# A change to a kernel

A Trainium2 kernel in raw Bass. Each change is traced through the code before it is run; then its result is given, and at the end why.

## The inputs

From the reference program:

~~~python
kernel_name = 'mk_adaln_d1_jaxref_r8_4649f5'
~~~

The reference program's inputs, by name, type and shape:

~~~text
L0_attn_x: float32 [4, 512, 256]
L0_attn_attn_norm_w: float32 [256]
L0_attn_ffn_norm_w: float32 [256]
L0_attn_w_qkv: float32 [768, 256]
L0_attn_w_o: float32 [256, 256]
L0_attn_w_up: float32 [1024, 256]
L0_attn_w_down: float32 [256, 512]
L0_ffn_Wg: float32 [704, 256]
L0_ffn_Wu: float32 [704, 256]
L0_ffn_Wd: float32 [256, 704]
L0_ffn_Wr: float32 [8, 256]
L0_ffn_Ag: float32 [8, 16, 256]
L0_ffn_Bg: float32 [8, 704, 16]
L0_ffn_Au: float32 [8, 16, 256]
L0_ffn_Bu: float32 [8, 704, 16]
L0_ffn_Ad: float32 [8, 16, 704]
L0_ffn_Bd: float32 [8, 256, 16]
L0_c: float32 [4, 256]
L0_wmod: float32 [256, 1536]
~~~

## The kernel

This version passes the check below. Parts that the changes do not touch are left out, as marked.

~~~python
from contextlib import ExitStack
import numpy as np
import concourse.bass as bass
from concourse import mybir
ALU = mybir.AluOpType
ACT = mybir.ActivationFunctionType
F32 = mybir.dt.float32
F32R = mybir.dt.float32r
BF16 = mybir.dt.bfloat16
AX_X = mybir.AxisListType.X
P = 128
B, S, D = 4, 512, 256
KT = D // P
HEADS, HD = 32, 8
BLOCK = S // 4
INTER = 512
MT = INTER // P
DFF = 704
E, R = 8, 16
EPS = 1e-5
SCALE = float(HD) ** -0.5
LORA_SCALE = 2.0
MASKED = -1e30
GH = 4
HALF = HEADS // 2
GQ = HALF // GH
BLOCKS = S // BLOCK
UNITS = 2 * BLOCKS
PARTS = 3
MROW = PARTS * 32
KS = MROW + GH
FF_TILES = [(m * P, min(P, DFF - m * P)) for m in range(-(-DFF // P))]
FT = len(FF_TILES)
VARIANTS = 3
SPLIT_WIDTHS = [("qk", KT * 2 * D), ("v", KT * D), ("up", KT * 2 * INTER), ("ag", KT * E * R),
                ("au", KT * E * R), ("wg", KT * DFF), ("wu", KT * DFF), ("bg", DFF), ("bu", DFF),
                ("wd", FT * D), ("ad", FT * E * R)]
PLAIN_WIDTHS = [("o", KT * D), ("down", MT * D), ("bd", D), ("r", KT * E)]
CONST_WIDTHS = [("cos", S), ("sin", S), ("ident", P), ("mean", P), ("swap", P), ("head", GH), ("before", E * E), ("one", 1)]
def layout(widths):
    places, at = {}, 0
    for name, width in widths:
        places[name] = (at, width)
        at += width
    return places, at
SPLIT, SPLIT_COLS = layout(SPLIT_WIDTHS)
PLAIN, PLAIN_COLS = layout(PLAIN_WIDTHS)
CONST, CONST_COLS = layout(CONST_WIDTHS)
CHUNK_WIDTHS = [KT * 3 * D] + 4 * [4 * S]
CHUNK_WIDTHS += [SPLIT_COLS - sum(CHUNK_WIDTHS)]
CHUNKS = [(sum(CHUNK_WIDTHS[:c]), width) for c, width in enumerate(CHUNK_WIDTHS)]
EARLY_CHUNKS = 3
def ff_steps():
    steps = [(0, 0), (1, 0), (0, 1), (0, 2)]
    for m in range(1, FT):
        steps += [(m, 1)] + ([(m + 1, 0)] if m + 1 < FT else []) + [(m, 2)]
    return steps
FF_STEPS = ff_steps()
FF_USED = [VARIANTS * m + v + 1 for m, v in FF_STEPS]
class Signal:
    def __init__(self, sem, per_row, before=0):
        self.sem, self.per_row, self.before = sem, per_row, before
    def count(self, row, k, ahead=0):
        return row * self.per_row + (self.before + k + ahead * self.per_row)
class Norm:
    def __init__(self, signals, std, rstd, where):
        (self.sum_ready, self.mean_ready, self.centred, self.sq_ready, self.square_mean, self.std_ready,
         self.rstd_ready, self.rstd_spread, self.scaled, self.shifted, self.rms_normed, self.n_hi_ready,
         self.n_lo_ready) = signals
        self.std, self.rstd, self.where = std, rstd, where
def adaln_kernel(nc, x, smalls, wmod, wsplit, wplain, consts, masks, out):
    with ExitStack() as ctx:
        def sb(name, shape, dt=F32):
            return ctx.enter_context(nc.sbuf_tensor(name, shape, dt))
        def signal(name, per_row, before=0):
            return Signal(ctx.enter_context(nc.semaphore(name)), per_row, before)
        w_hi = sb("w_hi", [P, SPLIT_COLS], F32R)
        w_lo = sb("w_lo", [P, SPLIT_COLS], F32R)
        w_plain = sb("w_plain", [P, PLAIN_COLS])
        const = sb("const", [P, CONST_COLS])
        mask = sb("mask", [P, 3, P], BF16)
        small = sb("small", [P, 2 * KT + KT * B])
        act_c = sb("act_c", [P, KT * B])
        mod_all = sb("mod_all", [P, 6 * KT, B])
# ... lines 85 to 95 left out
        with nc.sbuf_tensor("tile_f", [P, 16, S], F32) as tile_f:
# ... lines 97 to 102 left out
        rank = sb("rank", [P, S // P, E])
        pick = sb("pick", [P, 2, S // P, E])
        eps_col = sb("eps_col", [P, 1])
        pool_mark = sb("pool_mark", [P, 1])
        bank = ctx.enter_context(nc.psum_tensor("bank", [P, 8, S], F32))
        def hi_lo(name):
            at, width = SPLIT[name]
            return w_hi[:, at:at + width], w_lo[:, at:at + width]
        def plain(name):
            at, width = PLAIN[name]
            return w_plain[:, at:at + width]
        def con(name):
            at, width = CONST[name]
            return const[:, at:at + width]
# ... lines 117 to 126 left out
        silu_out = [arena[:, 2 + i, :] for i in range(2)]
        pair_tmp = [arena[:, 6 + i, :] for i in range(2)]
# ... lines 129 to 134 left out
        stages = [region.rearrange("p a s -> p (a s)") for region in (
            tile_f[:, 8:12, :], tile_f[:, 12:16, :], tile_f[:, 0:4, :], arena[:, 6:10, :], arena[:, 0:4, :],
            tile_f[:, 6:8, :])]
# ... lines 138 to 142 left out
        ff_hl = [(arena_r[:, 8 + 2 * i, :], arena_r[:, 9 + 2 * i, :]) for i in range(4)]
# ... lines 144 to 147 left out
        mask_loaded = signal("mask_loaded", 0)
        plain_loaded = signal("plain_loaded", 0)
        chunk_loaded = [signal(f"chunk_loaded{i}", 0) for i in range(len(CHUNKS))]
        ones_set = signal("ones_set", 0)
        chunk_hi = signal("chunk_hi", 0)
        chunk_lo = signal("chunk_lo", 0)
        cond_ready = signal("cond_ready", 0)
        mod_ready = signal("mod_ready", 0)
        mod_steps = signal("mod_steps", 0)
        zeroed = signal("zeroed", 0)
        mod_row = signal("mod_row", 1)
        front, rest = [Norm(
            [signal(f"{name}_{what}", per_row) for what, per_row in (
# ... lines 161 to 215 left out
        ff_prod = signal("ff_prod", FT * VARIANTS)
# ... lines 217 to 232 left out
        def slot(fill):
            at = (2, 4, 0)[slot_of[fill]]
            return bank[:, at:at + 2, :]
        def up_bank(m, part):
            return (3, 5, 0, 3)[m] + part
        def mod_ps(where):
            return bank[:, where, 0:6 * KT * B].rearrange("p (c b) -> p c b", b=B)
        def diagonal(flat, first):
            step = P + HD
            whole = flat[:, first:first + 7 * step + HD]
            return bass.AP(whole.tensor, whole.offset, [whole.ap[0], [step, 8], [1, HD]])
        def half_stacked(engine, row, half, ahead):
            for i in (2 * half, 2 * half + 1):
                engine.wait_ge(stacked[i].sem, stacked[i].count(row, PARTS * GQ * 16, ahead))
        def stack_tile(engine, row, i, ahead):
# ... lines 248 to 251 left out
                nc.gpsimd.tensor_tensor(pool_mark[:], con("one"), con("one"), ALU.mult)
            hi, lo = rope_hl[i]
            dest = k_st if is_k else q_st
            for part, src in enumerate((hi, lo, hi) if is_k else (hi, hi, lo)):
                for gq in range(GQ):
                    engine.dma_start(dest[32 * part:32 * part + 32, half * GQ + gq, :].bitcast(F32),
                                     src[32 * gq:32 * gq + 32, :].bitcast(F32)).then_inc(stacked[i].sem, 16)
        block = ctx.enter_context(nc.Block())
        @block.sync
        def _(sp):
            def load_chunk(c):
                at, width = CHUNKS[c]
                sp.dma_start(stages[c][:, 0:width], wsplit[:, at:at + width]).then_inc(chunk_loaded[c].sem, 16)
            sp.dma_start(h_next[:], x[0]).then_inc(x_loaded.sem, 16)
            sp.dma_start(small[:], smalls).then_inc(small_loaded.sem, 16)
            sp.dma_start(const[:], consts).then_inc(const_loaded.sem, 16)
            sp.dma_start(wm, wmod).then_inc(wmod_loaded.sem, 16)
            for c in (0, 1, 2, 5):
                load_chunk(c)
            sp.dma_start(mask[:], masks).then_inc(mask_loaded.sem, 16)
            sp.wait_ge(mod_ready.sem, 2)
            load_chunk(3)
            sp.dma_start(w_plain[:], wplain).then_inc(plain_loaded.sem, 16)
            sp.wait_ge(front.n_lo_ready.sem, KT)
            load_chunk(4)
            def load(to, row, loaded):
                sp.dma_start(to, x[bass.ds(row, 1)].rearrange("b p t s -> p (b t) s")).then_inc(loaded.sem, 16)
            def stack(row, ahead):
                for i in range(3):
                    stack_tile(sp, row, i, ahead)
            def row_steps(row, last):
                if not last:
                    sp.wait_ge(h_moved.sem, h_moved.count(row, 1))
                    load(h_next[:], row + 1, x_loaded)
                sp.wait_ge(out_ready.sem, out_ready.count(row, 0))
                half_stacked(sp, row, 1, 0)
                load(x_res, row, res_loaded)
                if not last:
                    stack(row, 1)
                sp.wait_ge(out_ready.sem, out_ready.count(row, 1))
                sp.dma_start(out[bass.ds(row, 1)].rearrange("b p t s -> p (b t) s"), out_tiles)\
                    .then_inc(stored.sem, 16)
            stack(0, 0)
            with sp.Fori(0, B - 1) as row:
                row_steps(row, False)
            row_steps(B - 1, True)
            sp.wait_ge(stored.sem, stored.count(B - 1, 16))
        @block.gpsimd
        def _(pool):
            def tile_sums(norm, src):
                nc.gpsimd.tensor_tensor(tile_sum, src[:, 0, :], src[:, 1, :], ALU.add).then_inc(norm.sum_ready.sem, 1)
            def square_sums(norm, row, n, ahead):
                pool.wait_ge(norm.sq_ready.sem, norm.sq_ready.count(row, n + 1, ahead))
                tile_sums(norm, sq)
            def rope_cos(row, i, ahead):
                pool.wait_ge(qk_copied.sem, qk_copied.count(row, i + 1, ahead))
                if i:
                    pool.wait_ge(rope_done.sem, rope_done.count(row, i, ahead))
                nc.gpsimd.tensor_tensor(q_cos, qk_sb[:, i % 2, :], con("cos"), ALU.mult).then_inc(cos_done.sem, 1)
            def spread_keys(row, u, ahead):
                blk, half = u % BLOCKS, u // BLOCKS
# ... lines 313 to 339 left out
            def first_units(row, ahead):
                pool.wait_ge(rope_lo.sem, rope_lo.count(row, 4, ahead))
                for u in range(2):
                    spread_keys(row, u, ahead)
                spread_values(row, 0, ahead)
            def row_steps(row, last):
                for u in range(UNITS):
                    if 2 <= u + 1 < UNITS:
                        spread_keys(row, u + 1, 0)
                    if u:
                        spread_values(row, u, 0)
                    if u == 1 and not last:
                        pool.wait_ge(x_loaded.sem, x_loaded.count(row, 16, 1))
                        pool.wait_ge(out_ready.sem, out_ready.count(row, 0))
                        tile_sums(front, h_next)
                    if u in (4, 7) and not last:
                        square_sums(front, row, 0 if u == 4 else 1, 1)
                square_sums(rest, row, 0, 0)
                pool.wait_ge(x2_ready.sem, x2_ready.count(row, KT))
                tile_sums(rest, h)
                if not last:
                    rope_cos(row, 0, 1)
                square_sums(rest, row, 1, 0)
                if not last:
                    for i in range(1, 4):
                        rope_cos(row, i, 1)
                    stack_tile(nc.gpsimd, row, 3, 1)
                    first_units(row, 1)
            pool.wait_ge(x_loaded.sem, 16)
            tile_sums(front, h_next)
            pool.wait_ge(front.sum_ready.sem, 1)
            nc.gpsimd.memset(k_st[MROW:P, :, :].bitcast(F32), 1.0).then_inc(ones_set.sem, 1)
            pool.wait_ge(ones_set.sem, 1)
            nc.gpsimd.memset(v_ex[:], 0.0).then_inc(ones_set.sem, 1)
            pool.wait_ge(ones_set.sem, 2)
            for a in range(2):
                flat = v_ex[:, 8 * a:8 * a + 8, :].rearrange("p j c -> p (j c)")
                nc.gpsimd.memset(diagonal(flat, P // 2), 1.0).then_inc(ones_set.sem, 1)
            for n in range(2):
                square_sums(front, 0, n, 0)
            pool.wait_ge(chunk_lo.sem, EARLY_CHUNKS)
            for i in range(4):
                rope_cos(0, i, 0)
            stack_tile(nc.gpsimd, 0, 3, 0)
            pool.wait_ge(ones_set.sem, 4)
            pool.wait_ge(chunk_lo.sem, len(CHUNKS))
            first_units(0, 0)
            with pool.Fori(0, B - 1) as row:
# ... lines 388 to 390 left out
        def _(act):
            act.wait_ge(small_loaded.sem, 16)
            nc.scalar.activation(act_c[:], small[:, 2 * KT:], ACT.Silu).then_inc(cond_ready.sem, 1)
            def chunk_highs(chunks):
                for c in chunks:
                    at, width = CHUNKS[c]
                    act.wait_ge(chunk_loaded[c].sem, 16)
                    nc.scalar.copy(w_hi[:, at:at + width], stages[c][:, 0:width]).then_inc(chunk_hi.sem, 1)
            def squares(norm, n, src):
                for t in range(KT):
                    last = nc.scalar.activation(sq[:, t, :], src[:, t, :], ACT.Square)
                last.then_inc(norm.sq_ready.sem, 1)
            def deviation(norm, row, n, ahead):
                act.wait_ge(norm.square_mean.sem, norm.square_mean.count(row, n + 1, ahead))
                nc.scalar.activation(norm.std[:], bank[:, norm.where, 0:S // P], ACT.Sqrt, bias=eps_col[:])\
                    .then_inc(norm.std_ready.sem, 1)
            def shift(norm, row, ahead, to, src, columns):
                for t in range(KT):
                    act.wait_ge(norm.scaled.sem, norm.scaled.count(row, t + 1, ahead))
                    last = nc.scalar.activation(to[:, t, :], src[:, t, :], ACT.Identity, bias=columns[:, t:t + 1])
                last.then_inc(norm.shifted.sem, 1)
                act.wait_ge(norm.shifted.sem, norm.shifted.count(row, 1, ahead))
            def front_squares(row, n, ahead):
                if n == 0:
                    act.wait_ge(front.centred.sem, front.centred.count(row, 1, ahead))
                else:
                    shift(front, row, ahead, h_next, h_next, front_mod[:, 0:KT])
                squares(front, n, h_next)
            def copy_qk(row, i, ahead):
                act.wait_ge(qk_proj.sem, qk_proj.count(row, i + 1, ahead))
                if i >= 2:
                    act.wait_ge(swapped.sem, swapped.count(row, i - 1, ahead))
                    act.wait_ge(cos_done.sem, cos_done.count(row, i - 1, ahead))
                nc.scalar.copy(qk_sb[:, i % 2, :], bank[:, 3 + i % 2, :]).then_inc(qk_copied.sem, 1)
            def rope_high(row, i, ahead):
                act.wait_ge(rope_done.sem, rope_done.count(row, i + 1, ahead))
                nc.scalar.copy(rope_hl[i][0], roped[:, i % 2, :]).then_inc(rope_hi.sem, 1)
            def copy_v(row, i, ahead):
                act.wait_ge(v_proj.sem, v_proj.count(row, i + 1, ahead))
                nc.scalar.copy(arena[:, 4 + i, :], bank[:, 7 if i == 0 else 1, :]).then_inc(v_copied.sem, 1)
            def rms_highs(norm, row, ahead):
                for t in range(KT):
                    act.wait_ge(norm.rms_normed.sem, norm.rms_normed.count(row, t + 1, ahead))
                    nc.scalar.copy(n_hi[:, t, :], xc[:, t, :]).then_inc(norm.n_hi_ready.sem, 1)
            def second_norm_highs():
                for t in range(KT):
                    nc.scalar.copy(n_hi[:, t, :], xc[:, t, :]).then_inc(rest.n_hi_ready.sem, 1)
            def front_projections(row, ahead):
                rms_highs(front, row, ahead)
                copy_qk(row, 0, ahead)
                if ahead:
                    nc.scalar.preload_act_table(ACT.Sqrt)
                    act.wait_ge(rest.centred.sem, rest.centred.count(row, 1))
                    squares(rest, 1, xc)
                copy_qk(row, 1, ahead)
                rope_high(row, 0, ahead)
                copy_qk(row, 2, ahead)
                rope_high(row, 1, ahead)
                if ahead:
                    deviation(rest, row, 1, 0)
                copy_qk(row, 3, ahead)
                rope_high(row, 2, ahead)
                if ahead:
                    act.wait_ge(x2_ready.sem, x2_ready.count(row, KT))
                copy_v(row, 0, ahead)
                if ahead:
                    shift(rest, row, 0, xc, xc, mod[:, 3 * KT:4 * KT])
                    act.wait_ge(v_proj.sem, v_proj.count(row, 2, ahead))
                    second_norm_highs()
                rope_high(row, 3, ahead)
                copy_v(row, 1, ahead)
            def max_to_rows(row, u):
                blk, half = u % BLOCKS, u // BLOCKS
                act.wait_ge(max_t.sem, max_t.count(row, u + 1))
                src = slot(("t", u))[MROW:KS, 0, :].rearrange("p (g s) -> p g s", s=P)
                nc.scalar.copy(q_st[MROW:KS, half * GQ:(half + 1) * GQ, blk * P:(blk + 1) * P], src)\
                    .then_inc(max_rows.sem, 1)
            def row_steps(row, last):
# ... lines 469 to 516 left out
                def gate_silu(n):
                    m, v = FF_STEPS[n]
                    width = FF_TILES[m][1]
                    act.wait_ge(gu_ready.sem, gu_ready.count(row, n + 1))
                    if n >= 2:
                        act.wait_ge(ff_prod.sem, ff_prod.count(row, n - 1))
                    nc.scalar.activation(silu_out[n % 2][0:width], bank[0:width, 2 + 2 * (m % 2), :], ACT.Silu)\
                        .then_inc(ff_silu.sem, 1)
                def product_high(j):
                    width = FF_TILES[FF_STEPS[j][0]][1]
                    act.wait_ge(ff_prod.sem, ff_prod.count(row, j + 1))
                    if j >= 4:
                        act.wait_ge(ff_used.sem, ff_used.count(row, FF_USED[j - 4]))
                    else:
                        if j == 1:
                            act.wait_ge(lora_lo.sem, lora_lo.count(row, 4))
                        if j % 2 == 0 and not last:
                            half_stacked(act, row, j // 2, 1)
                    nc.scalar.copy(ff_hl[j % 4][0][0:width], pair_tmp[j % 2][0:width]).then_inc(ff_hi.sem, 1)
                def copy_pick(kind):
                    act.wait_ge(pick_t.sem, pick_t.count(row, kind + 1))
                    nc.scalar.copy(picks_t[kind], bank[:, 6 + kind % 2, :]).then_inc(pick_copied.sem, 1)
                gate_silu(0)
                act.wait_ge(rest.n_lo_ready.sem, rest.n_lo_ready.count(row, 2 * KT))
                copy_pick(0)
                copy_pick(1)
                for i in range(4):
# ... lines 544 to 548 left out
                    act.wait_ge(lora_in.sem, lora_in.count(row, i + 1))
                    nc.scalar.copy(lora_hl[i][0], lora_tmp[i]).then_inc(lora_hi.sem, 1)
                gate_silu(1)
                for n in range(2, len(FF_STEPS)):
# ... lines 553 to 561 left out
            deviation(front, 0, 0, 0)
            chunk_highs(range(EARLY_CHUNKS))
            front_squares(0, 1, 0)
            deviation(front, 0, 1, 0)
            front_projections(0, 0)
            chunk_highs(range(EARLY_CHUNKS, len(CHUNKS)))
            with act.Fori(0, B - 1) as row:
                row_steps(row, False)
            row_steps(B - 1, True)
        @block.vector
        def _(dve):
            nc.vector.memset(eps_col[:], EPS).then_inc(zeroed.sem, 1)
            nc.vector.memset(l_max[:], 0.0).then_inc(stored.sem, 16)
            nc.vector.memset(mod[:], 0.0).then_inc(out_ready.sem, 1)
            def front_columns():
                dve.wait_ge(mod_ready.sem, 1)
                cols = slice(0, 2 * KT)
                nc.vector.tensor_copy(mod_all[:, cols, :], mod_ps(0)[:, cols, :]).then_inc(mod_steps.sem, 1)
                dve.wait_ge(mod_steps.sem, 1)
                part = mod_all[:, KT:2 * KT, :]
                nc.vector.tensor_scalar(part, part, 1.0, None, ALU.add).then_inc(mod_steps.sem, 1)
                dve.wait_ge(mod_steps.sem, 2)
            def other_columns():
                dve.wait_ge(mod_ready.sem, 2)
                cols = slice(2 * KT, 6 * KT)
                nc.vector.tensor_copy(mod_all[:, cols, :], mod_ps(2)[:, cols, :]).then_inc(mod_steps.sem, 1)
                dve.wait_ge(mod_steps.sem, 3)
                part = mod_all[:, 4 * KT:5 * KT, :]
                nc.vector.tensor_scalar(part, part, 1.0, None, ALU.add).then_inc(mod_steps.sem, 1)
                for n, c in enumerate((2, 5)):
                    part = mod_all[:, c * KT:(c + 1) * KT, :]
                    sign = gate_tmp[:, n * KT * B:(n + 1) * KT * B].rearrange("p (t b) -> p t b", b=B)
                    nc.vector.tensor_scalar(sign, part, 0.0, 2.0, ALU.is_ge, ALU.mult).then_inc(mod_steps.sem, 1)
                    dve.wait_ge(mod_steps.sem, 5 + 4 * n)
                    nc.vector.scalar_tensor_tensor(part, part, -1.0, part, ALU.mult, ALU.max).then_inc(mod_steps.sem, 1)
                    dve.wait_ge(mod_steps.sem, 6 + 4 * n)
                    nc.vector.tensor_scalar(part, part, 0.25, None, ALU.max).then_inc(mod_steps.sem, 1)
                    dve.wait_ge(mod_steps.sem, 7 + 4 * n)
                    nc.vector.scalar_tensor_tensor(part, sign, -1.0, part, ALU.add, ALU.mult).then_inc(mod_steps.sem, 1)
                dve.wait_ge(mod_steps.sem, 12)
            def chunk_lows(chunks):
                for c in chunks:
                    at, width = CHUNKS[c]
                    dve.wait_ge(chunk_hi.sem, c + 1)
                    nc.vector.tensor_tensor(w_lo[:, at:at + width], stages[c][:, 0:width],
                                            w_hi[:, at:at + width].bitcast(F32), ALU.subtract).then_inc(chunk_lo.sem, 1)
            def centre(norm, row, ahead, to, src):
                dve.wait_ge(norm.mean_ready.sem, norm.mean_ready.count(row, 1, ahead))
                for t in range(KT):
                    last = nc.vector.tensor_tensor(to[:, t, :], src[:, t, :], bank[:, norm.where, :], ALU.subtract)
                last.then_inc(norm.centred.sem, 1)
            def inverse(norm, row, n, ahead):
                dve.wait_ge(norm.std_ready.sem, norm.std_ready.count(row, n + 1, ahead))
                nc.vector.reciprocal(norm.rstd[:], norm.std[:]).then_inc(norm.rstd_ready.sem, 1)
            def scale(norm, row, n, ahead, to, src, columns, done):
                dve.wait_ge(norm.rstd_spread.sem, norm.rstd_spread.count(row, n + 1, ahead))
                for t in range(KT):
                    nc.vector.scalar_tensor_tensor(to[:, t, :], src[:, t, :], columns[:, t:t + 1],
                                                   bank[:, norm.where, :], ALU.mult, ALU.mult).then_inc(done.sem, 1)
            def n_lows(norm, row, n, ahead):
                for t in range(KT):
                    dve.wait_ge(norm.n_hi_ready.sem, norm.n_hi_ready.count(row, n * KT + t + 1, ahead))
                    nc.vector.tensor_tensor(n_lo[:, t, :], xc[:, t, :], n_hi[:, t, :].bitcast(F32), ALU.subtract)\
                        .then_inc(norm.n_lo_ready.sem, 1)
            def front_modulation(row, ahead):
                nc.vector.tensor_copy(front_mod[:], mod_all[:, 0:2 * KT, bass.ds(row + ahead, 1)]
                                      .rearrange("p c b -> p (c b)")).then_inc(front_mod_ready.sem, 1)
            def front_scale(row, ahead):
                dve.wait_ge(front_mod_ready.sem, front_mod_ready.count(row, 1, ahead))
                scale(front, row, 0, ahead, h_next, h_next, front_mod[:, KT:2 * KT], front.scaled)
            def front_rms(row, ahead):
                dve.wait_ge(front.shifted.sem, front.shifted.count(row, 1, ahead))
                scale(front, row, 1, ahead, xc, h_next, small[:, 0:KT], front.rms_normed)
                n_lows(front, row, 0, ahead)
            def rope_sin(row, i, ahead):
                dve.wait_ge(swapped.sem, swapped.count(row, i + 1, ahead))
                if i >= 2:
                    dve.wait_ge(rope_lo.sem, rope_lo.count(row, i - 1, ahead))
                nc.vector.tensor_tensor(roped[:, i % 2, :], bank[:, 5 + i % 2, :], con("sin"), ALU.mult)\
                    .then_inc(sin_done.sem, 1)
            def rope_add(row, i, ahead):
                dve.wait_ge(cos_done.sem, cos_done.count(row, i + 1, ahead))
                dve.wait_ge(sin_done.sem, sin_done.count(row, i + 1, ahead))
                nc.vector.tensor_tensor(roped[:, i % 2, :], roped[:, i % 2, :], q_cos, ALU.add)\
                    .then_inc(rope_done.sem, 1)
            def rope_low(row, i, ahead):
                dve.wait_ge(rope_hi.sem, rope_hi.count(row, i + 1, ahead))
                nc.vector.tensor_tensor(rope_hl[i][1], roped[:, i % 2, :], rope_hl[i][0].bitcast(F32),
                                        ALU.subtract).then_inc(rope_lo.sem, 1)
            def front_rope(row, ahead):
                if ahead:
# ... lines 653 to 671 left out
            def unit_max(row, u, ahead):
                if u:
                    dve.wait_ge(max_t.sem, max_t.count(row, u))
                for a in range(2):
                    n = 2 * u + a
                    dve.wait_ge(s1_ready.sem, s1_ready.count(row, n + 1, ahead))
                    nc.vector.tensor_reduce(neg_max[:, 2 * a:2 * a + 2, MROW:KS],
                                            slot(("s1", n)).rearrange("p a (h s) -> p a h s", s=P),
                                            AX_X, ALU.max, negate=True).then_inc(max_done.sem, 1)
            def row_steps(row, is_last):
# ... lines 682 to 727 left out
                def scale_gate(m):
                    dve.wait_ge(up_ready.sem, up_ready.count(row, m + 1))
                    if m >= 2:
                        dve.wait_ge(up_silu.sem, up_silu.count(row, m - 1))
                    nc.vector.tensor_tensor(gate_scaled[m % 2], mlp_rstd, bank[:, up_bank(m, 0), :], ALU.mult)\
                        .then_inc(gate_ready.sem, 1)
                def hidden_tile(m):
                    dve.wait_ge(up_silu.sem, up_silu.count(row, m + 1))
                    nc.vector.tensor_tensor(hidden[:, m, :], silu_out[m % 2], bank[:, up_bank(m, 1), :], ALU.mult)\
                        .then_inc(hidden_done.sem, 1)
# ... lines 738 to 766 left out
                def step(ins):
                    steps[0] += 1
                    ins.then_inc(l_steps.sem, 1)
                    return steps[0]
                def after(n):
                    dve.wait_ge(l_steps.sem, l_steps.count(row, n))
# ... lines 773 to 793 left out
                def spread_to(kind):
                    return spread_t[kind].rearrange("p (j e r) -> p j e r", j=S // P, r=R)
                def over_ranks(t):
                    return t.unsqueeze(3).broadcast_to([P, S // P, E, R])
# ... lines 798 to 809 left out
                def lora_input(i):
                    gate_up, kind = i % 2, i // 2
                    dve.wait_ge(pick_copied.sem, pick_copied.count(row, kind + 1))
                    nc.vector.tensor_tensor(lora_tmp[i], picks_t[kind], bank[:, gate_up, :], ALU.mult)\
                        .then_inc(lora_in.sem, 1)
                def lora_low(i):
                    dve.wait_ge(lora_hi.sem, lora_hi.count(row, i + 1))
                    nc.vector.tensor_tensor(lora_hl[i][1], lora_tmp[i], lora_hl[i][0].bitcast(F32), ALU.subtract)\
                        .then_inc(lora_lo.sem, 1)
                def ff_low(j):
                    width = FF_TILES[FF_STEPS[j][0]][1]
                    dve.wait_ge(ff_hi.sem, ff_hi.count(row, j + 1))
                    nc.vector.tensor_tensor(ff_hl[j % 4][1][0:width], pair_tmp[j % 2][0:width],
                                            ff_hl[j % 4][0][0:width].bitcast(F32), ALU.subtract)\
                        .then_inc(ff_lo.sem, 1)
                def ff_product(n):
                    m = FF_STEPS[n][0]
                    width = FF_TILES[m][1]
                    dve.wait_ge(ff_silu.sem, ff_silu.count(row, n + 1))
                    if n >= 2:
                        dve.wait_ge(ff_lo.sem, ff_lo.count(row, n - 1))
                    else:
                        dve.wait_ge(pick_t.sem, pick_t.count(row, n + 1))
                    nc.vector.tensor_tensor(pair_tmp[n % 2][0:width], silu_out[n % 2][0:width],
                                            bank[0:width, 3 + 2 * (m % 2), :], ALU.mult).then_inc(ff_prod.sem, 1)
                dve.wait_ge(lora_a.sem, lora_a.count(row, 1))
                ff_product(0)
                for kind in range(2):
                    if kind and not is_last:
                        half_stacked(dve, row, 0, 1)
                    lora_input(2 * kind)
# ... lines 841 to 858 left out
                dve.wait_ge(z_steps.sem, z_steps.count(row, 2))
                nc.vector.tensor_tensor(silu_out[0], silu_out[0], silu_out[1], ALU.add).then_inc(z_steps.sem, 1)
                if not is_last:
                    dve.wait_ge(z_steps.sem, z_steps.count(row, 2))
# ... lines 863 to 886 left out
        def _(pe):
            def product(to, w, w_cols, acts, rows, start, stop):
                (wh, wl), (ah, al) = w, acts
                nc.tensor.matmul(to, wl[rows, w_cols], ah[rows], start=start, stop=False)
                nc.tensor.matmul(to, wh[rows, w_cols], al[rows], start=False, stop=False)
                return nc.tensor.matmul(to, wh[rows, w_cols], ah[rows], start=False, stop=stop)
            def normed(w, width, cols, to, tile_ready=None):
                for kt in range(KT):
                    if tile_ready is not None:
                        tile_ready(kt)
                    last = product(to, w, slice(kt * width + cols.start, kt * width + cols.stop),
                                   (n_hi[:, kt, :], n_lo[:, kt, :]), slice(0, P), kt == 0, kt == KT - 1)
                return last
            def mean(norm, row, ahead):
                pe.wait_ge(norm.sum_ready.sem, norm.sum_ready.count(row, 1 if norm is front else 2, ahead))
                nc.tensor.matmul(bank[:, norm.where, :], con("mean"), tile_sum, start=True, stop=True)\
                    .then_inc(norm.mean_ready.sem, 1)
            def mean_squares(norm, row, n, ahead):
                sums = n + 2 if norm is front or n == 1 else 1
                pe.wait_ge(norm.sum_ready.sem, norm.sum_ready.count(row, sums, ahead))
                for j in range(S // P):
                    last = nc.tensor.matmul(bank[:, norm.where, j:j + 1], tile_sum[:, j * P:(j + 1) * P],
                                            con("mean")[:, 0:1], start=True, stop=True)
                last.then_inc(norm.square_mean.sem, 1)
            def spread_rstd(norm, row, n, ahead):
                pe.wait_ge(norm.rstd_ready.sem, norm.rstd_ready.count(row, n + 1, ahead))
                for j in range(S // P):
                    last = nc.tensor.matmul(bank[:, norm.where, j * P:(j + 1) * P],
                                            norm.rstd[:, j:j + 1].broadcast_to([P, P]), con("ident"),
                                            start=True, stop=True)
                last.then_inc(norm.rstd_spread.sem, 1)
            def swap(row, i, ahead):
                pe.wait_ge(qk_copied.sem, qk_copied.count(row, i + 1, ahead))
                if i >= 2:
                    pe.wait_ge(sin_done.sem, sin_done.count(row, i - 1, ahead))
                nc.tensor.matmul(bank[:, 5 + i % 2, :], con("swap"), qk_sb[:, i % 2, :], start=True, stop=True)\
                    .then_inc(swapped.sem, 1)
            def project_qk(row, i, ahead, tile_ready=None):
                first = (i // 2) * P + (i % 2) * D
                if i >= 2:
                    pe.wait_ge(qk_copied.sem, qk_copied.count(row, i - 1, ahead))
                normed(hi_lo("qk"), 2 * D, slice(first, first + P), bank[:, 3 + i % 2, :], tile_ready)\
                    .then_inc(qk_proj.sem, 1)
# ... lines 930 to 942 left out
            def front_projections(row, ahead):
                def tile_ready(kt):
                    pe.wait_ge(front.n_lo_ready.sem, front.n_lo_ready.count(row, kt + 1, ahead))
                project_qk(row, 0, ahead, tile_ready)
                project_qk(row, 1, ahead)
                if ahead:
                    mean(rest, row, 0)
                swap(row, 0, ahead)
                project_qk(row, 2, ahead)
                swap(row, 1, ahead)
                if ahead:
                    mean_squares(rest, row, 1, 0)
                project_qk(row, 3, ahead)
                swap(row, 2, ahead)
                if ahead:
                    spread_rstd(rest, row, 1, 0)
                project_v(0)
                swap(row, 3, ahead)
                project_v(1)
            def fill(row, kind, n):
                at = fills.index((kind, n))
                if at >= 3:
                    what, k = fills[at - 3]
                    pe.wait_ge(freed_by[what].sem, freed_by[what].count(row, k + 1))
                return slot((kind, n))
            def masked(to, which):
                nc.tensor.matmul(to, mask[:, 0, :], mask[:, which:which + 1, :].broadcast_to([P, GH, P]),
                                 start=True, stop=which == 2)
            def scores_for_max(row, n, ahead):
                u, a = n // 2, n % 2
                blk, half = u % BLOCKS, u // BLOCKS
                if a == 0:
                    pe.wait_ge(k_spread.sem, k_spread.count(row, u + 1, ahead))
                    if u in (0, BLOCKS):
                        half_stacked(pe, row, half, ahead)
                to = fill(row, "s1", n)
                for g in range(2):
                    masked(to[:, g, :], 1)
                for g in range(2):
                    gq = 2 * a + g
                    last = nc.tensor.matmul(to[:, g, :],
                                            q_st[0:MROW, half * GQ + gq, blk * P:(blk + 1) * P],
                                            k_ex[u % 2][0:MROW, gq, :, :], start=False, stop=True)
                last.then_inc(s1_ready.sem, 1)
            def row_steps(row, is_last):
                def max_transposed(u):
                    pe.wait_ge(max_done.sem, max_done.count(row, 2 * u + 2))
                    to = fill(row, "t", u)
                    for gq in range(GQ):
                        last = nc.tensor.transpose(to[0:KS, 0, gq * P:(gq + 1) * P], neg_max[:, gq, 0:KS], con("ident"))
                    last.then_inc(max_t.sem, 1)
# ... lines 994 to 1047 left out
                def mlp_input(kt):
                    pe.wait_ge(rest.n_lo_ready.sem, rest.n_lo_ready.count(row, kt + 1))
# ... lines 1050 to 1084 left out
                last.then_inc(route_ready.sem, 1)
                def ffn_input(kt):
                    pe.wait_ge(rest.n_lo_ready.sem, rest.n_lo_ready.count(row, KT + kt + 1))
                normed(hi_lo("ag"), E * R, slice(0, E * R), bank[:, 0, :], ffn_input)
                if not is_last:
                    pe.wait_ge(v_copied.sem, v_copied.count(row, 2, 1))
                    pe.wait_ge(sin_done.sem, sin_done.count(row, 4, 1))
                normed(hi_lo("au"), E * R, slice(0, E * R), bank[:, 1, :]).then_inc(lora_a.sem, 1)
                gate_banks = [(2, 3), (4, 5)]
                def base(m):
                    at, width = FF_TILES[m]
                    if m >= 2:
                        pe.wait_ge(ff_prod.sem, ff_prod.count(row, FF_STEPS.index((m - 2, 2)) + 1))
                    for name, where in zip(("wg", "wu"), gate_banks[m % 2]):
                        last = normed(hi_lo(name), DFF, slice(at, at + width), bank[0:width, where, :])
                    last.then_inc(gu_ready.sem, 1)
                def transposed_picks(kinds):
                    for kind in kinds:
                        pe.wait_ge(spread.sem, spread.count(row, kind + 1))
                        if kind >= 2:
                            pe.wait_ge(pick_copied.sem, pick_copied.count(row, kind - 1))
                        for j in range(S // P):
                            last = nc.tensor.transpose(bank[:, 6 + kind % 2, j * P:(j + 1) * P],
                                                       spread_t[kind][:, j * P:(j + 1) * P], con("ident"))
                        last.then_inc(pick_t.sem, 1)
# ... lines 1110 to 1114 left out
                def lora(m, v):
                    at, width = FF_TILES[m]
                    before = FF_STEPS.index((m, v - 1)) + 1
                    pe.wait_ge(ff_prod.sem, ff_prod.count(row, before))
                    if m == 0:
                        pe.wait_ge(lora_lo.sem, lora_lo.count(row, 2 * v))
                    for i, (name, where) in enumerate(zip(("bg", "bu"), gate_banks[m % 2])):
                        wh, wl = hi_lo(name)
                        ah, al = lora_hl[2 * (v - 1) + i]
                        to = bank[0:width, where, :]
                        cols = slice(at, at + width)
                        nc.tensor.matmul(to, wl[:, cols], ah, start=False, stop=False, skip_group_check=True)
                        nc.tensor.matmul(to, wh[:, cols], al, start=False, stop=False, skip_group_check=True)
                        last = nc.tensor.matmul(to, wh[:, cols], ah, start=False, stop=True, skip_group_check=True)
                    last.then_inc(gu_ready.sem, 1)
                def down(m, v):
                    n = FF_STEPS.index((m, v))
                    rows = slice(0, FF_TILES[m][1])
                    pe.wait_ge(ff_lo.sem, ff_lo.count(row, n + 1))
                    if v == 0:
                        for t in range(KT):
                            last = product(bank[:, 6 + t, :], hi_lo("wd"), slice(m * D + t * P, m * D + (t + 1) * P),
                                           ff_hl[n % 4], rows, m == 0, m == FT - 1)
                    else:
                        last = product(bank[:, v - 1, :], hi_lo("ad"), slice(m * P, (m + 1) * P),
                                       ff_hl[n % 4], rows, m == 0, m == FT - 1)
                        if m == FT - 1:
                            last.then_inc(z_ready.sem, 1)
                            return
                    last.then_inc(ff_used.sem, 1)
                lora(0, 1)
                pe.wait_ge(pick_copied.sem, pick_copied.count(row, 4))
# ... lines 1147 to 1170 left out
                last.then_inc(y_ready.sem, 1)
            def modulate(columns, where):
                for c in columns:
                    for kt in range(KT):
                        last = nc.tensor.matmul(mod_ps(where)[:, c, :],
                                                wm[:, kt * 6 * D + c * P:kt * 6 * D + (c + 1) * P],
                                                act_c[:, kt * B:(kt + 1) * B], start=kt == 0, stop=kt == KT - 1)
                last.then_inc(mod_ready.sem, 1)
# ... lines 1179 to 1187 left out
            spread_rstd(front, 0, 1, 0)
            pe.wait_ge(chunk_lo.sem, 1)
            front_projections(0, 0)
            pe.wait_ge(mask_loaded.sem, 16)
            pe.wait_ge(ones_set.sem, 4)
            pe.wait_ge(v_copied.sem, v_copied.count(0, 2))
            pe.wait_ge(sin_done.sem, sin_done.count(0, 4))
            scores_for_max(0, 0, 0)
            scores_for_max(0, 1, 0)
            pe.wait_ge(plain_loaded.sem, 16)
            pe.wait_ge(chunk_lo.sem, len(CHUNKS))
            with pe.Fori(0, B - 1) as row:
                row_steps(row, False)
            row_steps(B - 1, True)
def _tiles(w):
    n_out, n_in = w.shape
    tiles = -(-n_in // P)
    t = np.zeros((tiles * P, n_out), w.dtype)
    t[:n_in] = w.T
    return t.reshape(tiles, P, n_out).transpose(1, 0, 2).reshape(P, tiles * n_out)
def _columns(v):
    v = v.reshape(-1, KT, P)
    return v.transpose(2, 1, 0).reshape(P, -1)
def _constants():
# ... lines 1212 to 1215 left out
    rows = np.arange(P)
# ... lines 1217 to 1220 left out
    for part in range(PARTS):
# ... lines 1222 to 1225 left out
    before = np.tile((np.arange(E)[None, :] < np.arange(E)[:, None]).reshape(1, -1), (P, 1))
    parts = {"cos": np.tile(np.cos(angle), (P // HD, 1)), "sin": np.tile(np.sin(angle) * sign, (P // HD, 1)),
# ... lines 1228 to 1230 left out
def kernel(**inputs):
# ... lines 1232 to 1237 left out
    split = {"qk": _tiles(qkv[:2 * D]), "v": _tiles(qkv[2 * D:]), "up": _tiles(a["attn_w_up"]),
             "ag": _tiles(a["ffn_Ag"].reshape(E * R, D)), "au": _tiles(a["ffn_Au"].reshape(E * R, D)),
             "wg": _tiles(a["ffn_Wg"]), "wu": _tiles(a["ffn_Wu"]),
             "bg": a["ffn_Bg"].transpose(0, 2, 1).reshape(E * R, DFF),
             "bu": a["ffn_Bu"].transpose(0, 2, 1).reshape(E * R, DFF),
             "wd": _tiles(a["ffn_Wd"]), "ad": _tiles(a["ffn_Ad"].reshape(E * R, DFF))}
# ... lines 1244 to 1259 left out
    args = [nc.dram_tensor(f"in_{k}", v.shape, mybir.dt.from_np(v.dtype), kind="ExternalInput").ap()
            for k, v in arrays.items()]
    out = nc.dram_tensor("out_0", (B, P, KT, S), F32, kind="ExternalOutput").ap()
# ... lines 1263 to 1267 left out
~~~

## The check

Each version is built for the chip and then run in the instruction-level simulator with its race detector on. The run must end, and the outputs must be finite and agree with the reference within bounds. A version can fail by a data race, a semaphore race, a deadlock, NaN or inf, wrong values, a read of memory that it has not written, or a refusal by the build. The simulator fills memory that was never written with NaN and refuses most reads of bytes that still belong to an earlier tile. The race detector takes semaphore waits and drains, with what follows from them, as order. Queue order serves between TensorE's matmuls and transposes, except in the row-tile case below; on another engine it does not order a compute instruction's write after an earlier compute instruction's read, whatever the distance. It also counts as data races, when nothing orders them, two engines on one PSUM bank and 32-partition quadrant, reads included; two matmuls from different row tiles of one tiling mode into one bank and quadrant; and two Pool instructions in which different Q7 cores both read or both write the same 16 partitions, the cores being counted from each operand's start partition. A wait on an engine's compute instruction covers its earlier compute instructions. Most reads of SBUF or PSUM bytes last written under another tensor's name are refused, padding included.

## Change 1, to the kernel above

~~~diff
--- before.py
+++ after.py
@@ -31,6 +31,8 @@
 KS = MROW + GH
 FF_TILES = [(m * P, min(P, DFF - m * P)) for m in range(-(-DFF // P))]
 FT = len(FF_TILES)
+FULL = (FT - 1) * P
+TAIL = DFF - FULL
 VARIANTS = 3
 SPLIT_WIDTHS = [("qk", KT * 2 * D), ("v", KT * D), ("up", KT * 2 * INTER), ("ag", KT * E * R),
                 ("au", KT * E * R), ("wg", KT * DFF), ("wu", KT * DFF), ("bg", DFF), ("bu", DFF),
@@ -46,10 +48,36 @@
 SPLIT, SPLIT_COLS = layout(SPLIT_WIDTHS)
 PLAIN, PLAIN_COLS = layout(PLAIN_WIDTHS)
 CONST, CONST_COLS = layout(CONST_WIDTHS)
-CHUNK_WIDTHS = [KT * 3 * D] + 4 * [4 * S]
+def kept_runs():
+    start = {name: at for name, (at, _) in SPLIT.items()}
+    runs = [("bu_tail", start["bu"] + FULL, TAIL)]
+    runs += [(name, *SPLIT[name]) for name in ("qk", "v", "up", "ag", "au")]
+    for name in ("wg", "wu"):
+        runs += [(name, start[name] + kt * DFF, FULL) for kt in range(KT)]
+    for kt in range(KT):
+        runs += [("gu_tail", start[name] + kt * DFF + FULL, TAIL) for name in ("wg", "wu")]
+    runs += [("bg", *SPLIT["bg"]), ("bu", start["bu"], FULL)]
+    return runs + [(name, *SPLIT[name]) for name in ("wd", "ad")]
+KEPT_RUNS = kept_runs()
+KEPT = {}
+for _n, (_name, _, _) in enumerate(KEPT_RUNS):
+    KEPT.setdefault(_name, TAIL + sum(width for _, _, width in KEPT_RUNS[:_n]))
+CHUNK_WIDTHS = [TAIL + KT * 3 * D] + 4 * [4 * S]
 CHUNK_WIDTHS += [SPLIT_COLS - sum(CHUNK_WIDTHS)]
 CHUNKS = [(sum(CHUNK_WIDTHS[:c]), width) for c, width in enumerate(CHUNK_WIDTHS)]
 EARLY_CHUNKS = 3
+def chunk_runs(c):
+    first, width = CHUNKS[c]
+    pieces, at = [], 0
+    for _, src, run in KEPT_RUNS:
+        lo, hi = max(at, first), min(at + run, first + width)
+        if lo < hi:
+            if pieces and pieces[-1][0] + pieces[-1][2] == src + lo - at:
+                pieces[-1][2] += hi - lo
+            else:
+                pieces.append([src + lo - at, lo - first, hi - lo])
+        at += run
+    return pieces
 def ff_steps():
     steps = [(0, 0), (1, 0), (0, 1), (0, 2)]
     for m in range(1, FT):
@@ -74,8 +102,8 @@
             return ctx.enter_context(nc.sbuf_tensor(name, shape, dt))
         def signal(name, per_row, before=0):
             return Signal(ctx.enter_context(nc.semaphore(name)), per_row, before)
-        w_hi = sb("w_hi", [P, SPLIT_COLS], F32R)
-        w_lo = sb("w_lo", [P, SPLIT_COLS], F32R)
+        w_hi = sb("w_hi", [P, TAIL + SPLIT_COLS], F32R)
+        w_lo = sb("w_lo", [P, TAIL + SPLIT_COLS], F32R)
         w_plain = sb("w_plain", [P, PLAIN_COLS])
         const = sb("const", [P, CONST_COLS])
         mask = sb("mask", [P, 3, P], BF16)
@@ -106,7 +134,8 @@
         pool_mark = sb("pool_mark", [P, 1])
         bank = ctx.enter_context(nc.psum_tensor("bank", [P, 8, S], F32))
         def hi_lo(name):
-            at, width = SPLIT[name]
+            at = KEPT[name]
+            width = SPLIT[name][1] if name in SPLIT else KT * P
             return w_hi[:, at:at + width], w_lo[:, at:at + width]
         def plain(name):
             at, width = PLAIN[name]
@@ -151,6 +180,7 @@
         ones_set = signal("ones_set", 0)
         chunk_hi = signal("chunk_hi", 0)
         chunk_lo = signal("chunk_lo", 0)
+        tail_stacked = signal("tail_stacked", 0)
         cond_ready = signal("cond_ready", 0)
         mod_ready = signal("mod_ready", 0)
         mod_steps = signal("mod_steps", 0)
@@ -260,8 +290,9 @@
         @block.sync
         def _(sp):
             def load_chunk(c):
-                at, width = CHUNKS[c]
-                sp.dma_start(stages[c][:, 0:width], wsplit[:, at:at + width]).then_inc(chunk_loaded[c].sem, 16)
+                for at, to, width in chunk_runs(c):
+                    sp.dma_start(stages[c][:, to:to + width], wsplit[:, at:at + width])\
+                        .then_inc(chunk_loaded[c].sem, 16)
             sp.dma_start(h_next[:], x[0]).then_inc(x_loaded.sem, 16)
             sp.dma_start(small[:], smalls).then_inc(small_loaded.sem, 16)
             sp.dma_start(const[:], consts).then_inc(const_loaded.sem, 16)
@@ -394,8 +425,8 @@
             def chunk_highs(chunks):
                 for c in chunks:
                     at, width = CHUNKS[c]
-                    act.wait_ge(chunk_loaded[c].sem, 16)
-                    nc.scalar.copy(w_hi[:, at:at + width], stages[c][:, 0:width]).then_inc(chunk_hi.sem, 1)
+                    act.wait_ge(chunk_loaded[c].sem, 16 * len(chunk_runs(c)))
+                    nc.scalar.copy(w_hi[:, TAIL + at:TAIL + at + width], stages[c][:, 0:width]).then_inc(chunk_hi.sem, 1)
             def squares(norm, n, src):
                 for t in range(KT):
                     last = nc.scalar.activation(sq[:, t, :], src[:, t, :], ACT.Square)
@@ -565,12 +596,20 @@
             deviation(front, 0, 1, 0)
             front_projections(0, 0)
             chunk_highs(range(EARLY_CHUNKS, len(CHUNKS)))
+            act.wait_ge(chunk_hi.sem, len(CHUNKS))
+            act.wait_ge(chunk_lo.sem, len(CHUNKS))
+            for name, width in (("wd", D), ("ad", E * R)):
+                at = KEPT[name] + (FT - 1) * width
+                nc.scalar.copy(w_lo[TAIL:P, at:at + width], w_hi[0:TAIL, at:at + width].bitcast(F32))\
+                    .then_inc(tail_stacked.sem, 1)
             with act.Fori(0, B - 1) as row:
                 row_steps(row, False)
             row_steps(B - 1, True)
         @block.vector
         def _(dve):
             nc.vector.memset(eps_col[:], EPS).then_inc(zeroed.sem, 1)
+            for w in (w_hi, w_lo):
+                nc.vector.memset(w[:, 0:TAIL].bitcast(F32), 0.0).then_inc(tail_stacked.sem, 1)
             nc.vector.memset(l_max[:], 0.0).then_inc(stored.sem, 16)
             nc.vector.memset(mod[:], 0.0).then_inc(out_ready.sem, 1)
             def front_columns():
@@ -603,8 +642,9 @@
                 for c in chunks:
                     at, width = CHUNKS[c]
                     dve.wait_ge(chunk_hi.sem, c + 1)
-                    nc.vector.tensor_tensor(w_lo[:, at:at + width], stages[c][:, 0:width],
-                                            w_hi[:, at:at + width].bitcast(F32), ALU.subtract).then_inc(chunk_lo.sem, 1)
+                    cols = slice(TAIL + at, TAIL + at + width)
+                    nc.vector.tensor_tensor(w_lo[:, cols], stages[c][:, 0:width], w_hi[:, cols].bitcast(F32),
+                                            ALU.subtract).then_inc(chunk_lo.sem, 1)
             def centre(norm, row, ahead, to, src):
                 dve.wait_ge(norm.mean_ready.sem, norm.mean_ready.count(row, 1, ahead))
                 for t in range(KT):
@@ -819,7 +859,8 @@
                 def ff_low(j):
                     width = FF_TILES[FF_STEPS[j][0]][1]
                     dve.wait_ge(ff_hi.sem, ff_hi.count(row, j + 1))
-                    nc.vector.tensor_tensor(ff_hl[j % 4][1][0:width], pair_tmp[j % 2][0:width],
+                    to = ff_hl[j % 4][1] if width == P else ff_hl[j % 4][0][TAIL:P]
+                    nc.vector.tensor_tensor(to, pair_tmp[j % 2][0:width],
                                             ff_hl[j % 4][0][0:width].bitcast(F32), ALU.subtract)\
                         .then_inc(ff_lo.sem, 1)
                 def ff_product(n):
@@ -830,8 +871,9 @@
                         dve.wait_ge(ff_lo.sem, ff_lo.count(row, n - 1))
                     else:
                         dve.wait_ge(pick_t.sem, pick_t.count(row, n + 1))
-                    nc.vector.tensor_tensor(pair_tmp[n % 2][0:width], silu_out[n % 2][0:width],
-                                            bank[0:width, 3 + 2 * (m % 2), :], ALU.mult).then_inc(ff_prod.sem, 1)
+                    up = bank[:, 3 + 2 * (m % 2), :] if width == P else bank[TAIL:P, 2 + 2 * (m % 2), :]
+                    nc.vector.tensor_tensor(pair_tmp[n % 2][0:width], silu_out[n % 2][0:width], up, ALU.mult)\
+                        .then_inc(ff_prod.sem, 1)
                 dve.wait_ge(lora_a.sem, lora_a.count(row, 1))
                 ff_product(0)
                 for kind in range(2):
@@ -1095,8 +1137,11 @@
                     at, width = FF_TILES[m]
                     if m >= 2:
                         pe.wait_ge(ff_prod.sem, ff_prod.count(row, FF_STEPS.index((m - 2, 2)) + 1))
-                    for name, where in zip(("wg", "wu"), gate_banks[m % 2]):
-                        last = normed(hi_lo(name), DFF, slice(at, at + width), bank[0:width, where, :])
+                    if m < FT - 1:
+                        for name, where in zip(("wg", "wu"), gate_banks[m % 2]):
+                            last = normed(hi_lo(name), FULL, slice(at, at + width), bank[:, where, :])
+                    else:
+                        last = normed(hi_lo("gu_tail"), P, slice(0, P), bank[:, gate_banks[m % 2][0], :])
                     last.then_inc(gu_ready.sem, 1)
                 def transposed_picks(kinds):
                     for kind in kinds:
@@ -1123,21 +1168,27 @@
                         ah, al = lora_hl[2 * (v - 1) + i]
                         to = bank[0:width, where, :]
                         cols = slice(at, at + width)
+                        if i and m == FT - 1:
+                            wh, wl = w_hi[:, 0:2 * TAIL], w_lo[:, 0:2 * TAIL]
+                            to, cols = bank[:, gate_banks[m % 2][0], :], slice(0, 2 * TAIL)
                         nc.tensor.matmul(to, wl[:, cols], ah, start=False, stop=False, skip_group_check=True)
                         nc.tensor.matmul(to, wh[:, cols], al, start=False, stop=False, skip_group_check=True)
                         last = nc.tensor.matmul(to, wh[:, cols], ah, start=False, stop=True, skip_group_check=True)
                     last.then_inc(gu_ready.sem, 1)
                 def down(m, v):
                     n = FF_STEPS.index((m, v))
-                    rows = slice(0, FF_TILES[m][1])
                     pe.wait_ge(ff_lo.sem, ff_lo.count(row, n + 1))
+                    def part(to, weights, cols):
+                        if m < FT - 1:
+                            return product(to, weights, cols, ff_hl[n % 4], slice(0, P), m == 0, False)
+                        (wh, wl), both = weights, ff_hl[n % 4][0]
+                        nc.tensor.matmul(to, wl[:, cols], both, start=False, stop=False)
+                        return nc.tensor.matmul(to, wh[0:TAIL, cols], both[0:TAIL], start=False, stop=True)
                     if v == 0:
                         for t in range(KT):
-                            last = product(bank[:, 6 + t, :], hi_lo("wd"), slice(m * D + t * P, m * D + (t + 1) * P),
-                                           ff_hl[n % 4], rows, m == 0, m == FT - 1)
+                            last = part(bank[:, 6 + t, :], hi_lo("wd"), slice(m * D + t * P, m * D + (t + 1) * P))
                     else:
-                        last = product(bank[:, v - 1, :], hi_lo("ad"), slice(m * P, (m + 1) * P),
-                                       ff_hl[n % 4], rows, m == 0, m == FT - 1)
+                        last = part(bank[:, v - 1, :], hi_lo("ad"), slice(m * P, (m + 1) * P))
                         if m == FT - 1:
                             last.then_inc(z_ready.sem, 1)
                             return
@@ -1196,6 +1247,7 @@
             scores_for_max(0, 1, 0)
             pe.wait_ge(plain_loaded.sem, 16)
             pe.wait_ge(chunk_lo.sem, len(CHUNKS))
+            pe.wait_ge(tail_stacked.sem, 4)
             with pe.Fori(0, B - 1) as row:
                 row_steps(row, False)
             row_steps(B - 1, True)
~~~

### Trace

1. Hunks in order.
   - FULL = 640 and TAIL = 64. New tables `KEPT_RUNS`, `KEPT` and `chunk_runs`. Chunk 0 widens by 64.
   - `w_hi`/`w_lo` grow by 64 columns, and `hi_lo` uses `KEPT`.
   - Semaphore `tail_stacked` is added.
   - `load_chunk` issues several DMAs, and `chunk_highs` waits for 16 each.
   - ACT copies `w_hi[0:64]` into `w_lo[64:128]` for tile 5 of wd and ad. DVE zeroes columns 0:64. `chunk_lows` is shifted by 64.
   - `ff_low` puts the tail's low part in rows 64:128 of the high tile. `ff_product` reads `bank[64:128, 4]`.
   - `base`, `lora` and `down` handle tile 5 apart. PE waits `tail_stacked` 4.

2. Layout. SPLIT starts: qk 0, v 1024, up 1536, ag 3584, au 3840, wg 4096, wu 5504, bg 6912, bu 7616, wd 8320, ad 9856, total 10624. KEPT: bu_tail 64, qk 128, v 1152, up 1664, ag 3712, au 3968, wg 4224, wu 5504, gu_tail 6784, bg 7040, bu 7744, wd 8384, ad 9920, end 10688 = 64 + 10624. The tensors fit exactly. Growth is 512 bytes per partition over both, and the total cannot be formed from the printed lines.

3. Chunks are 1600, four of 2048, then 832; the last stage holds 1024. `chunk_runs`, as [source, to, width]:
   - c=0: [8256,0,64], [0,64,1536].
   - c=1: [1536,0,2048].
   - c=2: [3584,0,1152], [4800,1152,640], [5504,1792,256], sum 2048.
   - c=3: [5760,0,384], [6208,384,640], [4736,1024,64], [6144,1088,64], [5440,1152,64], [6848,1216,832], sum 2048. The last merges the wu tail (ends 6912), bg and 64 columns of bu, contiguous on both sides.
   - c=4: [7680,0,576], [8320,576,1472].
   - c=5: [9792,0,832].

   Every column is loaded once, in KEPT order.

4. Can the shared semaphore pass early? The Trainium skill (DMA page) says only the full count means that the data landed, and that several DMAs in flight on one semaphore can mislead a partial wait. Here the wait is `16 * len(chunk_runs(c))`: 32, 16, 48, 96, 32, 16. Each is the sum of all increments the semaphore ever gets, so no partial set meets it.

5. Stage 0 now reaches 1600 columns, so it touches 64 columns of `tile_f` slot 11, where 1536 stopped at slot 10. Does another startup buffer sit there? `stages[0]` is the whole of `tile_f[:, 8:12, :]`, and no printed alias names slot 11. The alias definitions are left out, so this stays unproved. Later users such as the rope are gated by `chunk_lo` at EARLY_CHUNKS, through Pool's `rope_cos`.

6. Are early weights there in time? PE waits `chunk_lo` 1 before the qk and v products. They occupy 128 to 1663, and chunk 0 writes 64 to 1663. Enough.

7. The ACT copy. It waits `chunk_hi` 6 (its own RAW; the queue alone would not serve) and `chunk_lo` 6, which orders DVE's earlier write of the same `w_lo` rows. Columns are wd 8384 + 5*256 = 9664, width 256, and ad 9920 + 640 = 10560, width 128. Rows 64:128 of tile 5 were padding zeros by `_tiles`. One input at partition 0 and an output at 64: the skill's engine pages model separate start quadrants for input and output, so this is an expressible operand.

8. Can the new ACT wait deadlock? DVE needs only `chunk_hi` for the lows, and ACT has issued all six highs. DVE's prologue is left out. However, Pool waits `chunk_lo` 6 before `first_units`, and PE waits it before its row loop, so DVE cannot depend on row scores before finishing the lows. Loading of chunks 3 and 4 depends on `mod_ready` and `front.n_lo_ready`, both before this point. No cycle is visible.

9. `tail_stacked` gets two DVE memsets and two ACT copies, total 4. PE waits 4, which only all of them together can meet. The memsets write zeros through `.bitcast(F32)` under the names `w_hi` and `w_lo`, the names PE reads, and no chunk touches columns 0:64.

10. `base`. For m < 5, `kt * 640 + at` reaches at most 640 + 640 = 1280, the kept wg width. For m = 5, `gu_tail` gives kt blocks of 128 columns, wg then wu, into bank 4: gate on partitions 0:64, up on 64:128. Before writing it waits `ff_prod` of (3,2), which follows ACT's last silu read of bank 4 for m = 3.

11. `lora` at m = 5. i = 0 uses bg columns 640:704 into `bank[0:64, 4]`. i = 1 uses `w_hi[:, 0:128]`, zeros then bu_tail, over all of bank 4, so the gate half receives zero and the up half its term. All have start=False. The Trainium skill's PSUM page says bits are per quadrant and column; base set them in all four quadrants, so these accumulate. Bu for m < 5 reads columns below 640 from 7744, which are bu itself; the wider slice reaching wd is never read there.

12. `ff_product` at n = 14, 16, 17: m % 2 = 1, so it reads `bank[64:128, 4]` with `silu_out[0:64]`. One input is PSUM and the other SBUF, so the rule on two SBUF inputs in different quadrants is not engaged. It waits `ff_silu`, and `lora(5, v)` waits `ff_prod`, so ACT, DVE and PE take bank 4 in turn.

13. `ff_low` for j = 14, 16, 17 uses slots 2, 0, 1. Its SBUF inputs both start at 0 and the output at 64. Could PE still read the old rows 64:128? ACT's `product_high(j)` waits `ff_used` for step j-4 and raises `ff_hi`, which DVE waits: j = 14 waits for FF_USED[10] = 11, after (3,1). ACT's older full-height write comes before that `ff_hi` too. A later overwrite must already follow PE's read, and PE's read follows `ff_lo`.

14. `down` at m = 5: `wl` over 128 rows times `both` gives wl·hi + wh·lo, then wh·hi over 64 rows. That is the same three terms. `both` is fully written, rows 0:64 by ACT and 64:128 by DVE, and `ff_lo` covers both. The start flag stays at m = 0 and stop stays on the last matmul. The K = 64 matmul begins at row 0; no second row tile of its mode is used.

15. Weighing. Values, counts and bank ordering all close. The riskiest new access is PE's 128-row read of `both` with `wl`, closed by `pe.wait_ge(ff_lo.sem, ff_lo.count(row, n + 1))` and `pe.wait_ge(tail_stacked.sem, 4)`. Residual risk lies in slot 11 and in the left-out DVE prologue. The forecast is a pass.

Verdict before the run: it passes the check (chance of passing: 86 in 100).

### Result

The version passed the check. It also gave the right result on a Trainium2 chip.

## Why change 1 passed

A near version failed with a data race:

~~~text
RaceCondition: Serialization hazard (Pool instruction with Q7 core 6 writing SBUF partitions 96-111 then Pool instruction with Q7 core 0 writing SBUF partitions 96-111): the earlier instruction is Pool instruction #8 and engine Pool is only synchronized with Pool instructions through #6 when the current instruction issues; two Q7 cores both reading, or both writing, the same 16 SBUF partitions at the same time can corrupt data and hang the Pool engine (seen on trn2 hardware). Make the Pool engine wait for the earlier instruction's completion before it issues the current one.
Earlier instruction:
I-211 :  PL Memset out=[dt.float32@w_lo_set:[[10688, 128], [1, 64]]] mode=Const constant=0 
[cut]
~~~

From that version to this one:

~~~diff
--- before.py
+++ after.py
@@ -400,6 +400,4 @@
             tile_sums(front, h_next)
             pool.wait_ge(front.sum_ready.sem, 1)
-            for w in (w_hi, w_lo):
-                nc.gpsimd.memset(w[:, 0:TAIL].bitcast(F32), 0.0)
             nc.gpsimd.memset(k_st[MROW:P, :, :].bitcast(F32), 1.0).then_inc(ones_set.sem, 1)
             pool.wait_ge(ones_set.sem, 1)
@@ -611,4 +609,6 @@
         def _(dve):
             nc.vector.memset(eps_col[:], EPS).then_inc(zeroed.sem, 1)
+            for w in (w_hi, w_lo):
+                nc.vector.memset(w[:, 0:TAIL].bitcast(F32), 0.0).then_inc(tail_stacked.sem, 1)
             nc.vector.memset(l_max[:], 0.0).then_inc(stored.sem, 16)
             nc.vector.memset(mod[:], 0.0).then_inc(out_ready.sem, 1)
@@ -1248,5 +1248,5 @@
             pe.wait_ge(plain_loaded.sem, 16)
             pe.wait_ge(chunk_lo.sem, len(CHUNKS))
-            pe.wait_ge(tail_stacked.sem, 2)
+            pe.wait_ge(tail_stacked.sem, 4)
             with pe.Fori(0, B - 1) as row:
                 row_steps(row, False)
~~~

The easiest place to break is the zeroing of the new columns 0 to 63 in `w_hi` and `w_lo`, which full-height matmuls read through `w_hi[:, 0:2 * TAIL]`. Here DVE does it: `nc.vector.memset(w[:, 0:TAIL].bitcast(F32), 0.0).then_inc(tail_stacked.sem, 1)`. Two such memsets and two ACT copies make 4, and PE waits `pe.wait_ge(tail_stacked.sem, 4)` before its row loop.

The near version had Pool do the memsets, without an increment, between `pool.wait_ge(front.sum_ready.sem, 1)` and the memset of `k_st[MROW:P, :, :]`. Counted from start partition 0, core 6 writes partitions 96-111 of `w_lo`. The `k_st` operand starts at `MROW` = 96, so there core 0 writes 96-111. The message names the `w_lo_set` memset as Pool instruction #8, with Pool synchronized only through #6. The later instruction is cut from the message and is likely the `k_st` memset.

The deciding rule comes from the message: Pool must wait when different Q7 cores write the same 16 partitions. The Trainium skill's GPSIMD page agrees that consecutive Pool instructions are no barrier between cores. With the memsets on DVE, the existing `sum_ready` wait again covers Pool's preceding instruction, `tile_sums(front, h_next)`.

The trace in hindsight. The forecast was right. Step 9 decided the initialisation: it names the DVE writers of both tensors and counts 2 + 2 = 4 increments against PE's wait.

Recounting gives the same chunk pieces, 10688 columns, tail steps 14, 16, 17 and `FF_USED[10]` = 11.

The trace never asked about Q7 core mapping, the near version's hazard; it only placed the memsets on DVE. Step 5 (slot 11), step 8 (DVE prologue) and the later overwrite in step 13 rested on left-out lines. Step 7 leaned on a start-quadrant model that the skill states for the Vector engine, while the copy is ACT's. The result settles these for this version: no race, no hang, and a copy from partition 0 to 64 that is legal and right on the chip.

To carry over. When a memset is added on Pool beside one that starts at another partition, count the Q7 cores from each operand's start and, where different Q7 cores write the same 16 partitions, require a completion wait or an explicit drain between them. If it moves to another engine, check that its reader's semaphore count includes the new increments.
